# A change to a kernel

A Trainium2 kernel in raw Bass. Each change is traced through the code before it is run; then its result is given, and at the end why.

## The inputs

From the reference program:

~~~python
kernel_name = 'mk_xattn_ffn_d1_seqx_r8_fb1ef3'
~~~

The reference program's inputs, by name, type and shape:

~~~text
x: float32 [16, 128, 128]
ctx_1024: float32 [16, 128, 128]
mask_BxS2_if1: int32 [16, 128]
L0_xattn_Wq: float32 [128, 128]
L0_xattn_Wk: float32 [128, 128]
L0_xattn_Wv: float32 [128, 128]
L0_xattn_Wo: float32 [128, 128]
L0_ffn_wg: float32 [8, 128]
L0_ffn_w1: float32 [8, 256, 128]
L0_ffn_w3: float32 [8, 256, 128]
L0_ffn_w2: float32 [8, 128, 256]
~~~

## The kernel

This version passes the check below. Parts that the changes do not touch are left out, as marked.

~~~python
from contextlib import ExitStack
import numpy as np
import concourse.bass as bass
from concourse import mybir
F32 = mybir.dt.float32
F32R = mybir.dt.float32r
I32 = mybir.dt.int32
ALU = mybir.AluOpType
ACT = mybir.ActivationFunctionType
X = mybir.AxisListType.X
P = 128
B, S, D = 16, 128, 128
H, HD = 16, 8
NG, NJ = 4, 4
R = 32
QB = 4
NQ = B // QB
T = QB * S
E, I = 8, 256
NB = E * I // P
SCALE = float(HD) ** -0.5
NEG = -1.0e9 / SCALE
EPS = 1e-5
SH = 3
CT = 128
ROUTED = 2 * (NQ - 1) * T
FULL_TILES = (ROUTED - E * (CT - 1) + CT - 1) // CT
FIRST_TILES = (ROUTED - E) // CT + E
NT = (2 * B * S - E) // CT + E
NTS = (FULL_TILES, NT - FULL_TILES)
NC = B * S // CT
REG = B * S + CT
RW = D + 1
PAIRS = 2 * B * S
IN_RANGE = "counts are at most the capacity of a region, and the table ends in a minimum with the last row or expert"
XR, GR, YR = 15, 3, 14
def split_constant(v):
    bits = np.float32(v).view(np.uint32)
    hi = np.uint32(bits & np.uint32(0xFFFFF000)).view(np.float32)
    return float(hi), float(np.float32(np.float32(v) - hi))
C_ID, C_CQ, C_CK, C_ONE, C_HEAD, C_BATCH, C_LOW, C_BIAS = 0, 128, 129, 130, 132, 148, 152, 216
C_TRI, C_ALL, C_BASE, C_FULL, C_UPTO, C_IDS, C_STEP, C_TILE = 344, 472, 600, 608, 632, 888, 888 + 2 * B, 904 + 2 * B
C_N = C_TILE + NT
C_PAD, C_END = C_N, C_N + RW
def constants():
    c = np.zeros((P, C_END), np.float32)
    p = np.arange(P)
    r = p % R
    c[:, C_ID:C_ID + P] = np.eye(P)
    c[:, C_CQ] = np.where((r >= 16) & (r < 24), -1.0, np.where((r == 24) | (r == 25), 1.0, 0.0))
    c[:, C_CK] = np.where((r >= 8) & (r < 16), -1.0, 0.0)
    c[:, C_ONE] = (r == 24) | (r == 25)
    for h in range(H):
        c[:, C_HEAD + h] = p % H == h
    for b in range(QB):
        c[:, C_BATCH + b] = (p // H) % QB == b
    for e in range(E):
        c[:, C_LOW + E * e:C_LOW + E * e + e] = 1.0
    c[:, C_TRI:C_TRI + P] = p[:, None] < p[None, :]
    c[:, C_ALL:C_ALL + P] = 1.0
    c[:, C_FULL:C_FULL + NC] = CT * np.arange(NC)
    for e in range(E):
        c[:, C_BASE + e] = REG * e
    for m in range(2 * E):
        c[:, C_UPTO + 2 * E * m:C_UPTO + 2 * E * m + m + 1] = 1.0
        c[:, C_STEP + m] = 0.0 if m == 2 * E - 1 else -(E - 1) * I if m == E - 1 else I
    for b in range(B):
        for k in range(2):
            c[:, C_IDS + 2 * b + k] = (k * B + b) * S + p
    c[:, C_TILE:C_TILE + NT] = np.arange(NT)
    c[:, C_PAD + D] = np.int32(PAIRS).view(np.float32)
    hi, lo = split_constant(NEG)
    for j in range(NJ):
        c[0, C_BIAS + R * j + 24] = hi
        c[0, C_BIAS + R * j + 25] = lo
    return c
WORK_BANKS, STACK_BANKS = (6, 7), (0, 1, 6, 7)
EARLY_FILLS = {4: [("x2T", 0)], 6: [("lg", 0)], 10: [("rk", 0)], 12: [("x2T", 1)], 14: [("lg", 1)], 18: [("rk", 1)]}
LAST_FILLS = {2: [("x2T", 2)], 4: [("lg", 2)], 7: [("rk", 2)], 8: [("cn", 0)]}
WEIGHT_STEPS = {0: [0, 1], 2: [2, 3], 3: [4], 4: [5], 8: [6], 9: [7], 12: [8], 14: [9], 16: [10], 17: [11]}
END_FILLS = [("x2T", NQ - 1), ("lg", NQ - 1), ("rk", NQ - 1), ("cn", 1)]
def last_fills(tick):
    return LAST_FILLS.get(tick, [])
# ... lines 84 to 108 left out
STACKS = [(0, 0), (1, 0), (1, 1), (1, 2), (1, 3), (0, 1), (0, 2), (0, 3)]
NS = len(STACKS)
def stacks(u):
    return sorted(STACKS, reverse=True, key=lambda s: s[0]) if u == 0 else STACKS
def program(nc, x, ctx_in, mask, Wq, Wk, Wv, Wo, wg, w1, w3, w2, consts, xg, ys, out):
    slot, bank_of, turn, uses = slot_order()
    with ExitStack() as stack:
        def sb(name, shape, dt=F32):
            return stack.enter_context(nc.sbuf_tensor(name, shape, dt))
        def sem(name):
            return stack.enter_context(nc.semaphore(name))
        cst = sb("cst", [P, C_N])
# ... lines 121 to 146 left out
        origin = sb("origin", [P, 2 * E + 1])
        ended = sb("ended", [P, 2 * E + 1])
        step = sb("step", [P, 2 * E])
        tab = sb("tab", [P, 2, NT], I32)
        pad = sb("pad", [P, E], I32)
        bias_w = sb("bias_w", [P, P], F32R)
        ones_b = sb("ones_b", [P, QB, P], F32R)
        stats = sb("stats", [P, QB, 6])
        mv = sb("mv", [P, 2 * NQ, QB, 2])
        ve = sb("ve", [P, QB])
        rstd = sb("rstd", [P, 2 * NQ, QB])
        halves = sb("halves", [P, QB])
        x_hi = sb("x_hi", [P, T], F32R)
# ... lines 160 to 164 left out
        st_hi = sb("st_hi", [P, SH, T], F32R)
        st = sb("st", [P, 2, 2, NG, T], F32R)
        bd = sb("bd", [P, 6, NG * NJ * P], F32R)
        m_neg = sb("m_neg", [P, QB * H])
        m_hi = sb("m_hi", [P, QB * H], F32R)
        m_hl = sb("m_hl", [P, 2, QB * H])
        mT = sb("mT", [P, P])
        m_bd = sb("m_bd", [P, H, P], F32R)
        unused = sb("unused", [P, 1])
        big = sb("big", [P, 4, 2048])
        oT = w_nat[:, :, :].rearrange("p (k a) d -> p k (a d)", k=2)
        rz = sb("rz", [P, H])
        on = sb("on", [P, P])
        onT = sb("onT", [P, P])
# ... lines 179 to 188 left out
        def bd_slot(k, n):
            return bd[:, 3 * (1 - k) + n % 3, :].rearrange("p (g j q) -> p g j q", g=NG, j=NJ)
# ... lines 191 to 195 left out
        def sent_rows(q):
            if q == 2:
                return st_hi[:, :, :].bitcast(F32).rearrange("p s t -> p (s t)")[:, 0:2 * QB * RW].rearrange("p (b k c) -> p b k c", b=QB, k=2)
            return rows2[:, q % 3, :, :, :]
        x2s = [cT, ck]
        def routing_scratch(q):
            gt, eq = (x2s[q % 2][:, k * QB * E * E:(k + 1) * QB * E * E].rearrange("p (b e f) -> p b e f", b=QB, e=E) for k in range(2))
            return gt, eq
# ... lines 204 to 218 left out
        bank = [stack.enter_context(nc.psum_tensor(f"bank{k}", [P, 512], F32)) for k in range(8)]
        def work_bank(name):
            return bank[bank_of[name]]
        s1 = bank[0:4]
        s2 = [bank[2], bank[3]]
        ob = [bank[4], bank[5]]
        def s1_ring(u):
            return 2 if u else 4
# ... lines 227 to 253 left out
        setup_ready = sem("setup_ready")
# ... lines 255 to 261 left out
        sthi_ready = sem("sthi_ready")
        bd_cleared = sem("bd_cleared")
        kbd_ready = [sem(f"kbd_ready{k}") for k in range(3)]
        qbd_ready = [sem(f"qbd_ready{k}") for k in range(3)]
        s1_full, max_done = sem("s1_full"), sem("max_done")
        mhl_ready = sem("mhl_ready")
        first_half = sem("first_half")
        mbd_ready = sem("mbd_ready")
        s2_full, prob_ready = sem("s2_full"), sem("prob_ready")
        o_full, oT_ready = sem("o_full"), sem("oT_ready")
        oq_full, on_ready = sem("oq_full"), sem("on_ready")
        on_full, onT_ready = sem("on_full"), sem("onT_ready")
        y_full, x2_done = sem("y_full"), sem("x2_done")
        whi_ready, wlo_ready = sem("whi_ready"), sem("wlo_ready")
# ... lines 276 to 281 left out
        def into_sbuf(name):
            return work_taken[bank_of[name]]
        def taken(engine, name):
            engine.wait_ge(into_sbuf(name), turn[name] + 1)
        def stacks_in(engine, u, is_k):
            for k, (kind, _) in enumerate(stacks(u)):
                if kind == is_k:
                    taken(engine, ("st", u, k))
        def diagonal_in(engine, k, n):
            engine.wait_ge((kbd_ready if k else qbd_ready)[n % 3], 16 * NJ * (n // 3 + 1) - (32 if k and n % 3 == 0 else 0))
            if k and n == 0:
                engine.wait_ge(first_half, 32)
        x_d = x.rearrange("(u b) s d -> u s b d", b=QB)
        out_d = out.rearrange("(u b) s d -> u s b d", b=QB)
        mask_d = mask.rearrange("(u b) s -> u (b s)", b=QB)
        def stack_columns(ws):
            heads = ws[:, :, :, :].rearrange("p k g (j r) -> p (k g j) r", j=NJ)
            return heads[:, :, 0:3 * HD].rearrange("p h (t d) -> p h t d", t=3)
        def three_times(w):
            return w.rearrange("p k (h d) -> p (k h) d", d=HD).unsqueeze(2).to_broadcast([P, 2 * H, 3, HD])
        block = stack.enter_context(nc.Block())
        @block.sync
        def _(sp):
            def load(u):
                sp.dma_start(x_all[:, QB * u:QB * (u + 1), :], x_d[u]).then_inc(in_x[u], 16)
                sp.dma_start(ctxT[:, u, :], ctx_in[u]).then_inc(in_ctx[u], 16)
# ... lines 308 to 316 left out
            def block_diagonal(k, n):
                u, b = divmod(n, QB)
                stacks_in(sp, u, k)
                if n >= 3:
                    sp.wait_ge(s1_full if k else s2_full, NG * (n - 2))
                else:
                    sp.wait_ge(bd_cleared, 3 if k else 6)
                for j in range(2 if k and n == 0 else NJ):
                    rows = slice(R * j, R * (j + 1))
                    sp.dma_start(bd_slot(k, n)[rows, :, j, :].bitcast(F32), st[rows, u % 2, k, :, b * S:(b + 1) * S].bitcast(F32)
                                 ).then_inc((kbd_ready if k else qbd_ready)[n % 3], 16)
            for u in range(NQ + 1):
                if u == NQ:
                    sp.wait_ge(work_full, slot["V", NQ - 1] + 1)
                    sp.wait_ge(ck_ready, NQ)
# ... lines 332 to 341 left out
            def fill_pads():
                sp.wait_ge(pad_ready, 1)
                sp.dma_start(xg[E * REG:E * REG + CT, :], consts[:, C_PAD:C_PAD + RW]).then_inc(padded, 16)
                _, at = nc.values_load_multi_w_load_instructions(pad[0:1, :], [mybir.EngineType.SP], min_val=0, max_val=E * REG - CT,
                                                                 skip_runtime_bounds_check_because=IN_RANGE)
                for row in at:
                    sp.dma_start(xg[bass.ds(row, CT), :], consts[:, C_PAD:C_PAD + RW]).then_inc(padded, 16)
            def open_phase(f):
                if f:
                    fill_pads()
                sp.wait_ge(tab_ready, f + 1)
                _, at = nc.values_load_multi_w_load_instructions(tab[0:1, 0, NTS[0] * f:NTS[0] * f + NTS[f]], [mybir.EngineType.SP],
                                                                 min_val=0, max_val=E * REG, skip_runtime_bounds_check_because=IN_RANGE)
                for q in (range(3) if f == 0 else range(3, NQ)):
                    for k in range(2):
                        sp.wait_ge(sent[q][k], 16 * QB)
                if f:
                    sp.wait_ge(padded, 16 * (E + 1))
                return list(at)
            rows = open_phase(0)
            sp.wait_ge(o_full, 3 * QB)
            for n in range(NT):
                if n == NTS[0]:
                    rows += open_phase(1)
                if n >= XR:
                    sp.wait_ge(t_full, n - XR + 1)
                    sp.wait_ge(ysb_out[(n - XR) % YR], 16 * ((n - XR) // YR + 1))
                sp.dma_start(xt[n % XR], xg[bass.ds(rows[n], CT), :]).then_inc(in_t[n % XR], 16)
            def results_back(count):
                for k in range(YR):
                    sp.wait_ge(ysb_out[k], 16 * ((count - 1 - k) // YR + 1))
# ... lines 373 to 394 left out
        def _(pe):
            def columns(first, last):
                pe.wait_ge(tab_ready, 1 if first < NTS[0] else 2)
                _, at = nc.values_load_multi_w_load_instructions(tab[0:1, 1, first:last], [mybir.EngineType.PE],
                                                                 min_val=0, max_val=(E - 1) * I, skip_runtime_bounds_check_because=IN_RANGE)
                return list(at)
            col = []
            def claim(name):
                if turn[name]:
                    pe.wait_ge(into_sbuf(name), turn[name])
                return work_bank(name)
            def split_product(o, w_parts, m_parts, extra=None):
                pairs = [(w_parts[0], m_parts[0]), (w_parts[0], m_parts[1]), (w_parts[1], m_parts[0])]
                if extra is not None:
                    pairs.append(extra)
                for k, (w, m) in enumerate(pairs):
                    last = nc.tensor.matmul(o, w, m, start=(k == 0), stop=(k == len(pairs) - 1))
                return last
            def transpose4(name, pieces):
                o = claim(name)
                for k, piece in enumerate(pieces):
                    last = nc.tensor.transpose(o[0:piece.shape[1], P * k:P * k + piece.shape[0]], piece,
                                               ident[0:piece.shape[0], 0:piece.shape[0]])
                last.then_inc(work_full, 1)
            pe.wait_ge(in_c, 16)
            def heads_by_query(n):
                pe.wait_ge(oT_ready, n + 1)
                for half in range(2):
                    last = nc.tensor.transpose(ob[n % 2][:, (2 + half) * P:(3 + half) * P], oT[:, n % 2, half * P:(half + 1) * P], ident)
                last.then_inc(oq_full, 1)
            def heads_by_dim(n):
                pe.wait_ge(on_ready, n + 1)
                nc.tensor.transpose(ob[n % 2][:, 0:P], on[:, :], ident).then_inc(on_full, 1)
            def project_out(n):
                pe.wait_ge(onT_ready, n + 1)
                if n == 0:
                    pe.wait_ge(in_wo, 16)
                nc.tensor.matmul(ob[n % 2][:, P:2 * P], onT[:, :], wo_s[:, :], start=True, stop=True).then_inc(y_full, 1)
# ... lines 433 to 455 left out
            def transpose_tokens(u):
                pe.wait_ge(xn_ready, QB * (u + 1))
                transpose4(("xT", u), [xn[:, b, :] for b in range(QB)])
            def transpose_maxima(u):
                pe.wait_ge(mhl_ready, u + 1)
                transpose4(("MT", u), [m_hl[:, :, :].rearrange("p a m -> p (a m)")])
            def context_values(u):
                o = claim(("V", u))
                pe.wait_ge(in_ctx[u], 16)
                if u == 0:
                    pe.wait_ge(in_wv, 16)
                for b in range(QB):
                    last = nc.tensor.matmul(o[:, b * D:(b + 1) * D], ctxT[:, u, b * S:(b + 1) * S], wvT[:, :], start=True, stop=True)
                last.then_inc(work_full, 1)
            def front(u):
# ... lines 471 to 485 left out
                for k, (is_k, g) in enumerate(stacks(u)):
# ... lines 487 to 495 left out
                    if is_k and g == 0:
                        pe.wait_ge(cklo_ready, u + 1)
                        pe.wait_ge(mask_ready, u + 1)
                        if u == 0:
                            pe.wait_ge(setup_ready, 2)
                    parts = (ws_hi[:, is_k, g, :], ws_lo[:, is_k, g, :])
                    if is_k:
# ... lines 503 to 522 left out
            for u in range(NQ + 1):
                front(u)
                for b in range(QB + 1):
                    for g in range(NG):
                        if u >= 1 and b < QB:
                            n = QB * (u - 1) + b
                            k = NG * n + g
                            if g == 0:
                                diagonal_in(pe, 0, n)
                            if k >= 2:
                                pe.wait_ge(prob_ready, k - 1)
                            if k == 0:
                                pe.wait_ge(setup_ready, 3)
                            if b == 0:
                                pe.wait_ge(mbd_ready, NG * (u - 1) + g + 1)
                            nc.tensor.matmul(s2[k % 2][:, :], ones_b[:, b, :],
                                             m_bd[:, NJ * g:NJ * (g + 1), :].rearrange("p h q -> p (h q)"),
                                             start=True, stop=False)
                            nc.tensor.matmul(s2[k % 2][:, :], st[:, (u - 1) % 2, 1, g, b * S:(b + 1) * S],
                                             bd_slot(0, n)[:, g, :, :].rearrange("p j q -> p (j q)"),
                                             start=False, stop=True).then_inc(s2_full, 1)
                        if u < NQ and b >= 1:
                            n = QB * u + b - 1
                            k = NG * n + g
                            if g == 0:
                                if b == 1:
                                    stacks_in(pe, u, 0)
# ... lines 550 to 553 left out
                            nc.tensor.matmul(s1[k % s1_ring(u)][:, :], st[:, u % 2, 0, g, (b - 1) * S:b * S],
                                             bd_slot(1, n)[:, g, :, :].rearrange("p j q -> p (j q)"),
                                             start=True, stop=True).then_inc(s1_full, 1)
                        if u >= 1 and b >= 1 and g == 1:
                            values(QB * (u - 1) + b - 1)
# ... lines 559 to 572 left out
            def turn_tile(n):
                pe.wait_ge(in_t[n % XR], 16 * (n // XR + 1))
                if n >= 2:
                    pe.wait_ge(tlo_ready, n - 1)
                nc.tensor.transpose(tb[n % 2], xt[n % XR][:, 0:D], ident).then_inc(t_full, 1)
            first_high = bd[:, 0:3:2, :]
            first_low = [wt_lo[k].rearrange("p k c -> p (k c)") for k in range(2)]
            second = bd[:, 4:6, :]
            def hidden(n):
                pe.wait_ge(tlo_ready, n + 1)
                if n >= 2:
                    pe.wait_ge(gg_ready, n - 1)
                h = hb[n % 2]
                both = h[:, :].rearrange("p (k i) -> p k i", k=2)
                nc.tensor.matmul(both, t_lo[n % 2], first_high[:, :, bass.ds(col[n], I)], start=True, stop=False)
                nc.tensor.matmul(both, t_hi[n % 2], first_high[:, :, bass.ds(col[n], I)], start=False, stop=False)
                for k in range(2):
                    last = nc.tensor.matmul(h[:, k * I:(k + 1) * I], t_hi[n % 2], first_low[k][:, bass.ds(col[n], I)],
                                            start=False, stop=(k == 1))
                last.then_inc(h_full, 1)
            def turn_hidden(n):
                pe.wait_ge(gg_ready, n + 1)
                if n >= 2:
                    pe.wait_ge(glo_ready, n - 1)
                for c in range(2):
                    last = nc.tensor.transpose(gb[n % 2][:, c * P:(c + 1) * P], gg[n % 2][:, c * P:(c + 1) * P], ident)
                last.then_inc(gT_full, 1)
            def down(n):
                pe.wait_ge(glo_ready, n + 1)
                if n == 0:
                    pe.wait_ge(x2_done, B)
                else:
                    pe.wait_ge(ysb_ready, n)
                o = yb[:, 0:2 * D].rearrange("p (k d) -> p k d", k=2)
                for c in range(2):
                    w = second[:, :, bass.ds(col[n] + c * P, D)]
                    nc.tensor.matmul(o, g_hi[n % GR][:, c * P:(c + 1) * P], w, start=(c == 0), stop=False)
                    last = nc.tensor.matmul(o, g_lo[n % GR][:, c * P:(c + 1) * P], w, start=False, stop=(c == 1))
                last.then_inc(down_done, 1)
# ... lines 612 to 641 left out
        def _(act):
            def copy(o, i):
                return nc.scalar.activation(o, i, ACT.Copy)
            def full(name):
                act.wait_ge(work_full, slot[name] + 1)
# ... lines 647 to 650 left out
            def clear_diagonal(k):
                act.wait_ge(in_c, 16)
                nc.scalar.activation(bd[:, k, :], cst[:, C_ID:C_ID + 1].to_broadcast([P, NG * NJ * P]), ACT.Copy, scale=0.0
                                     ).then_inc(bd_cleared, 1)
            clear_diagonal(0)
            clear_diagonal(1)
            act.wait_ge(in_w, 32)
            act.wait_ge(ws_cleared, 1)
            copy(stack_columns(ws_hi), three_times(w_nat[:, 0:2, :])).then_inc(ws_ready, 1)
            def take_heads(n):
                act.wait_ge(o_full, n + 1)
                if n >= 2:
                    act.wait_ge(oq_full, n - 1)
                copy(oT[:, n % 2, :], ob[n % 2][:, 0:2 * P]).then_inc(oT_ready, 1)
            def take_normalised(n):
                act.wait_ge(on_full, n + 1)
                if n:
                    act.wait_ge(y_full, n)
                copy(onT[:, :], ob[n % 2][:, 0:P]).then_inc(onT_ready, 1)
            def take_weights(k):
                if k == 0:
                    act.wait_ge(in_w13, 32)
                    act.wait_ge(s1_full, NG * B)
                if k == NB // 2:
                    act.wait_ge(in_w2, 16)
                    act.wait_ge(s2_full, NG * (B - 2))
                copy(wt_hi[k // 4][:, 4 * (k % 4):4 * (k % 4) + 4, :].rearrange("p k c -> p (k c)"),
                     raw[k // 4][:, 512 * (k % 4):512 * (k % 4 + 1)]).then_inc(whi_ready, 1)
            def prepare(q):
                full(("x2T", q))
                if q >= 2:
                    act.wait_ge(work_full, slot["lg", q - 2] + 1)
                    act.wait_ge(rows_ready, q - 1)
                copy(x2s[q % 2][:, :], work_bank(("x2T", q))[:, :]).then_inc(into_sbuf(("x2T", q)), 1)
            def squash(q):
                act.wait_ge(dif_ready, q + 1)
                nc.scalar.activation(th[:, :, :], dif[:, :, :], ACT.Tanh, scale=0.5).then_inc(th_ready, 1)
            def next_tokens(u, step):
                if step == 1 and u < NQ:
                    full(("xT", u))
                    copy(x_hi[:, :], work_bank(("xT", u))[:, :]).then_inc(xhi_ready, 1)
                if step == 3 and u < NQ:
                    act.wait_ge(ck_ready, u + 1)
                    copy(ck_hi[:, :], ck[:, :]).then_inc(ckhi_ready, 1)
            next_tokens(0, 3)
            next_tokens(0, 1)
            clear_diagonal(2)
            for u in range(NQ + 1):
# ... lines 699 to 701 left out
                if u < NQ:
# ... lines 703 to 712 left out
                    for k, (is_k, g) in enumerate(stacks(u)):
# ... lines 714 to 716 left out
                        full(("st", u, k))
                        if k >= SH:
                            taken(act, ("st", u, k - SH))
                        elif u:
                            taken(act, ("st", u - 1, NS + k - SH))
                        src = work_bank(("st", u, k))[:, :]
                        if is_k:
                            i = copy(st_hi[:, n % SH, :], src)
                        else:
                            i = nc.scalar.activation(st_hi[:, n % SH, :], src, ACT.Identity, bias=cst[:, C_ONE:C_ONE + 1])
                        i.then_inc(sthi_ready, 1)
                if u == NQ:
                    take_normalised(last_n)
                for b in range(QB + 1 if u else 0):
                    for g in range(NG):
                        if b == QB and u < NQ:
                            next_tokens(u + 1, g)
# ... lines 734 to 748 left out
                        if b < QB:
                            n = QB * (u - 1) + b
                            k = NG * n + g
                            act.wait_ge(s2_full, k + 1)
                            if g == 0 and n >= 2:
                                act.wait_ge(o_full, n - 1)
                            nc.scalar.activation(prob[n % 2][:, NJ * g:NJ * (g + 1), :].rearrange("p h q -> p (h q)"),
                                                 s2[k % 2][:, :], ACT.Exp, scale=SCALE).then_inc(prob_ready, 1)
                        if u == NQ:
                            for k in WEIGHT_STEPS.get(NG * b + g, []):
# ... lines 759 to 767 left out
            def round_tile(n):
                act.wait_ge(t_full, n + 1)
                if n >= 2:
                    act.wait_ge(h_full, n - 1)
                copy(t_hi[n % 2], tb[n % 2]).then_inc(thi_ready, 1)
            def round_hidden(n):
                act.wait_ge(gT_full, n + 1)
                if n >= GR:
                    act.wait_ge(down_done, n - GR + 1)
                copy(g_hi[n % GR], gb[n % 2][:, 0:I]).then_inc(ghi_ready, 1)
            round_tile(0)
            for n in range(NT + 3):
# ... lines 780 to 792 left out
        def _(pool):
            steps = [0]
            def own(ins):
                steps[0] += 1
                ins.then_inc(pool_done, 1)
                pool.wait_ge(pool_done, steps[0])
            def load_mask(u):
                if u:
                    pool.wait_ge(mask_ready, u)
                pool.dma_start(mask_i[:, :], mask_d[u].partition_broadcast(P)).then_inc(in_mask[u], 16)
            load_mask(0)
            nc.gpsimd.memset(halves[:, :], -0.5)
            nc.gpsimd.memset(ws_hi[:, :, :, :].bitcast(F32), 0.0)
            nc.gpsimd.memset(ws_lo[:, :, :, :].bitcast(F32), 0.0).then_inc(ws_cleared, 1)
            def inverse_deviation(m):
                pool.wait_ge(var_ready, m + 1)
                own(nc.gpsimd.tensor_scalar(ve[:, :], mv[:, m, :, 1], EPS, None, ALU.add))
                nc.gpsimd.tensor_tensor(rstd[:, m, :], ve[:, :], halves[:, :], ALU.pow).then_inc(rstd_ready, 1)
            inverse_deviation(0)
            def mask_context(u):
                pool.wait_ge(in_ctx[u], 16)
                pool.wait_ge(mask_ready, u + 1)
                if u:
                    pool.wait_ge(cklo_ready, u)
                nc.gpsimd.tensor_tensor(ck[:, :], ctxT[:, u, :], keep[:, u % 2, :], ALU.mult).then_inc(ck_ready, 1)
            def send(n, k):
                if n % QB:
                    pool.wait_ge(sent[n // QB][k], 16 * (n % QB))
                pool.indirect_dma_start(xg, bass.IndirectOffsetOnAxis(rows_i[:, n, k:k + 1], 0), sent_rows(n // QB)[:, n % QB, k, :],
                                        None, bounds_check=E * REG - CT - 1, oob_is_err=False).then_inc(sent[n // QB][k], 16)
            def send_quartet(q):
                pool.wait_ge(rows_ready, q + 1)
                for m in range(2 * QB):
                    send(QB * q + m // 2, m % 2)
            mask_context(0)
            load_mask(1)
            stacks_in(pool, 0, 1)
            pool.wait_ge(bd_cleared, 3)
            for j in range(2, NJ):
                rows = slice(R * j, R * (j + 1))
                pool.dma_start(bd_slot(1, 0)[rows, :, j, :].bitcast(F32), st[rows, 0, 1, :, 0:S].bitcast(F32)).then_inc(first_half, 16)
            for u in range(NQ + 1):
                if u:
                    taken(pool, ("MT", u - 1))
                    if u >= 2:
                        pool.wait_ge(s2_full, NG * QB * (u - 1))
                    for g in range(NG):
                        nc.gpsimd.tensor_tensor(m_bd[:, NJ * g:NJ * (g + 1), :], mT[:, :].unsqueeze(1).to_broadcast([P, NJ, P]),
                                                cst[:, C_HEAD + NJ * g:C_HEAD + NJ * (g + 1)].unsqueeze(2).to_broadcast([P, NJ, P]),
                                                ALU.mult).then_inc(mbd_ready, 1)
                if u + 1 < NQ:
                    inverse_deviation(u + 1)
                    mask_context(u + 1)
                    if u + 2 < NQ:
                        load_mask(u + 2)
                if u + 1 == NQ:
                    inverse_deviation(NQ)
                    inverse_deviation(NQ + 1)
                    send_quartet(0)
            inverse_deviation(NQ + 2)
            send_quartet(1)
            send_quartet(2)
            inverse_deviation(NQ + 3)
            for n in range(NT):
                pool.wait_ge(ysb_ready, n + 1)
                pool.wait_ge(in_t[n % XR], 16 * (n // XR + 1))
                back = 2 if n < NT - 6 else 4
                if n >= back:
                    pool.wait_ge(ysb_out[(n - back) % YR], 16 * ((n - back) // YR + 1))
                pool.indirect_dma_start(ys, bass.IndirectOffsetOnAxis(xt[n % XR][:, D:RW].bitcast(I32), 0), y_sb[n % YR], None,
                                        bounds_check=PAIRS - 1, oob_is_err=False).then_inc(ysb_out[n % YR], 16)
                if n == 1:
                    send_quartet(NQ - 1)
        @block.vector
        def _(dve):
            steps = [0]
            def mark(ins):
                steps[0] += 1
                ins.then_inc(dve_done, 1)
                return steps[0]
            def own(ins):
                dve.wait_ge(dve_done, mark(ins))
            def full(name):
                dve.wait_ge(work_full, slot[name] + 1)
            marked = [0]
            def row_statistics(n0, b):
                marked[0] = mark(nc.vector.bn_stats(stats[:, b, :], x_all[:, n0 + b, :]))
            def mean_variance(m):
                dve.wait_ge(dve_done, marked[0])
                for b in range(QB):
                    ins = nc.vector.bn_aggr(mv[:, m, b, :], stats[:, b, :])
                    if b < QB - 1:
                        mark(ins)
                ins.then_inc(var_ready, 1)
            def statistics(n0, m):
                for b in range(QB):
                    row_statistics(n0, b)
                mean_variance(m)
            def normalise_batch(n0, m, b):
# ... lines 892 to 899 left out
                if m >= NQ:
                    nc.vector.tensor_scalar(sent_rows(m - NQ)[:, b, :, 0:D], x_all[:, n0 + b, :].unsqueeze(1).to_broadcast([P, 2, D]),
                                            mv[:, m, b, 0:1], rstd[:, m, b:b + 1], ALU.subtract, ALU.mult).then_inc(xn_ready, 1)
                    return
                nc.vector.tensor_scalar(xn[:, b, :], x_all[:, n0 + b, :], mv[:, m, b, 0:1], rstd[:, m, b:b + 1],
                                        ALU.subtract, ALU.mult).then_inc(xn_ready, 1)
            def normalise(n0, m):
                for b in range(QB):
                    normalise_batch(n0, m, b)
            def masks(u, step):
                if step == 0:
                    dve.wait_ge(in_mask[u], 16)
                    if u >= 2:
                        dve.wait_ge(work_full, slot["st", u - 2, NS - 1] + 1)
                        dve.wait_ge(ck_ready, u - 1)
                    marked[0] = mark(nc.vector.tensor_scalar(nokeep[:, u % 2, :], mask_i[:, :], 0, None, ALU.is_equal))
                else:
                    dve.wait_ge(dve_done, marked[0])
                    nc.vector.tensor_scalar(keep[:, u % 2, :], nokeep[:, u % 2, :].bitcast(F32), -1.0, 1.0, ALU.mult, ALU.add
                                            ).then_inc(mask_ready, 1)
            def clear_values(k):
                own(nc.vector.memset(va[k][:, :, :], 0.0))
                v = va[k].rearrange("p (m i j) r -> p m i j r", i=2, j=NJ)
                nc.vector.memset(v[:, :, 0, :, 16:17], 1.0)
                nc.vector.memset(v[:, :, 1, :, 17:18], 1.0).then_inc(va_cleared, 1)
# ... lines 925 to 931 left out
            nc.vector.memset(ended[:, 0:1], 0.0)
            nc.vector.memset(cum[:, 0, :], 0.0).then_inc(setup_ready, 1)
            dve.wait_ge(in_w, 32)
            dve.wait_ge(ws_ready, 1)
            nc.vector.tensor_tensor(stack_columns(ws_lo), three_times(w_nat[:, 0:2, :]), stack_columns(ws_hi).bitcast(F32), ALU.subtract
                                    ).then_inc(ws_ready, 1)
            nc.vector.tensor_copy(bias_w[:, :], cst[:, C_BIAS:C_BIAS + P]).then_inc(setup_ready, 1)
            def ones_b_columns():
                nc.vector.tensor_copy(ones_b[:, :, :], cst[:, C_BATCH:C_BATCH + QB].unsqueeze(2).to_broadcast([P, QB, P])
                                      ).then_inc(setup_ready, 1)
            def context_rest(u):
                dve.wait_ge(ckhi_ready, u + 1)
                nc.vector.tensor_tensor(ck_lo[:, :], ck[:, :], ck_hi[:, :].bitcast(F32), ALU.subtract).then_inc(cklo_ready, 1)
            def take_projection(n):
                dve.wait_ge(y_full, n + 1)
                nc.vector.tensor_tensor(x_all[:, n, :], ob[n % 2][:, P:2 * P], x_all[:, n, :], ALU.add).then_inc(x2_done, 1)
            def normalise_heads(n):
                dve.wait_ge(oq_full, n + 1)
                heads = ob[n % 2][:, 2 * P:4 * P].rearrange("p (m r) -> p m r", r=R)
                own(nc.vector.reciprocal(rz[:, :].rearrange("p (m i) -> p m i", i=2), heads[:, :, 16:18]))
                if n:
                    dve.wait_ge(on_full, n)
                nc.vector.tensor_tensor(on[:, :].rearrange("p (m i d) -> p m i d", i=2, d=HD),
                                        heads[:, :, 0:16].rearrange("p m (i d) -> p m i d", i=2),
                                        rz[:, :].rearrange("p (m i) -> p m i", i=2).unsqueeze(3).to_broadcast([P, 8, 2, HD]),
                                        ALU.mult).then_inc(on_ready, 1)
            def round_maxima():
                own(nc.vector.tensor_copy(m_hi[:, :], m_neg[:, :]))
                nc.vector.tensor_copy(m_hl[:, 0, :], m_hi[:, :].bitcast(F32))
                nc.vector.tensor_tensor(m_hl[:, 1, :], m_neg[:, :], m_hi[:, :].bitcast(F32), ALU.subtract).then_inc(mhl_ready, 1)
            def second_statistics(q):
                dve.wait_ge(x2_done, QB * (q + 1))
                statistics(QB * q, NQ + q)
            def routing_step(q, k):
# ... lines 966 to 981 left out
                if k == 2:
                    for b in range(QB):
                        ins = nc.vector.tensor_tensor(cum[:, QB * q + b + 1, :], cum[:, QB * q + b, :], sel[:, b, :], ALU.add)
                        dve.wait_ge(dve_done, mark(ins))
                    nc.vector.tensor_tensor(ew[:, :, :], sel[:, :, :], lg[:, :, :], ALU.mult).then_inc(sel_ready, 1)
                    dve.wait_ge(sel_ready, q + 1)
                    own(nc.vector.tensor_reduce(lsum[:, :], ew[:, :, :], X, ALU.add))
                    nc.vector.scalar_tensor_tensor(dif[:, :, :], lg[:, :, :], 2.0, lsum[:, :].unsqueeze(2).to_broadcast([P, QB, E]),
                                                   ALU.mult, ALU.subtract).then_inc(dif_ready, 1)
                    own(nc.vector.tensor_scalar(which[:, :, 0, :], rank[:, :, :], 0.0, None, ALU.is_equal))
                    own(nc.vector.tensor_scalar(which[:, :, 1, :], rank[:, :, :], 1.0, None, ALU.is_equal))
            def place_rows(q):
                full(("rk", q))
                ins = nc.vector.tensor_tensor(place[:, :, :], work_bank(("rk", q))[:, 0:QB * E].rearrange("p (b e) -> p b e", e=E),
                                              cst[:, C_BASE:C_BASE + E].unsqueeze(1).to_broadcast([P, QB, E]), ALU.add)
                ins.then_inc(into_sbuf(("rk", q)), 1)
                taken(dve, ("rk", q))
                own(nc.vector.tensor_tensor(spread[:, :, :, :], place[:, :, :].unsqueeze(2).to_broadcast([P, QB, 2, E]), which[:, :, :, :],
                                            ALU.mult))
                own(nc.vector.tensor_reduce(line[:, 0:2 * QB].rearrange("p (b k) -> p b k", k=2), spread[:, :, :, :], X, ALU.add))
                nc.vector.tensor_copy(rows_i[:, QB * q:QB * (q + 1), :].rearrange("p b k -> p (b k)"), line[:, 0:2 * QB]).then_inc(rows_ready, 1)
                dve.wait_ge(rows_ready, q + 1)
            def weigh(q):
                dve.wait_ge(th_ready, q + 1)
                own(nc.vector.tensor_scalar(ew[:, :, :], th[:, :, :], 0.5, 0.5, ALU.mult, ALU.add))
                own(nc.vector.tensor_tensor(spread[:, :, :, :], ew[:, :, :].unsqueeze(2).to_broadcast([P, QB, 2, E]), which[:, :, :, :],
                                            ALU.mult))
                own(nc.vector.tensor_reduce(wgt[:, QB * q:QB * (q + 1), :], spread[:, :, :, :], X, ALU.add))
            upto = cst[:, C_UPTO:C_UPTO + 4 * E * E].rearrange("p (m f) -> p m f", f=2 * E)
            base = cst[:, C_BASE:C_BASE + E]
            def counts(f):
                full(("cn", f))
                nc.vector.tensor_copy(cnt[:, :], work_bank(("cn", f))[:, 0:E]).then_inc(into_sbuf(("cn", f)), 1)
                taken(dve, ("cn", f))
            def tiles_of(out_tiles, first, last, compare):
                c = last - first
                need = x2s[0][:, 0:E * c].rearrange("p (e f) -> p e f", e=E)
                own(nc.vector.tensor_tensor(need, cnt[:, :].unsqueeze(2).to_broadcast([P, E, c]),
                                            cst[:, C_FULL + first:C_FULL + last].unsqueeze(1).to_broadcast([P, E, c]), compare))
                own(nc.vector.tensor_reduce(out_tiles, need, X, ALU.add))
# ... lines 1022 to 1079 left out
            def rest_of_weights(k):
                dve.wait_ge(whi_ready, k + 1)
                if k == NB // 2:
                    dve.wait_ge(s2_full, NG * (B - 1))
                piece = slice(4 * (k % 4), 4 * (k % 4) + 4)
                nc.vector.tensor_tensor(wt_lo[k // 4][:, piece, :].rearrange("p k c -> p (k c)"), raw[k // 4][:, 512 * (k % 4):512 * (k % 4 + 1)],
                                        wt_hi[k // 4][:, piece, :].rearrange("p k c -> p (k c)").bitcast(F32),
                                        ALU.subtract).then_inc(wlo_ready, 1)
            def split_tokens(u):
                full(("xT", u))
                dve.wait_ge(xhi_ready, u + 1)
                nc.vector.tensor_tensor(x_lo[:, :], work_bank(("xT", u))[:, :], x_hi[:, :].bitcast(F32),
                                        ALU.subtract).then_inc(into_sbuf(("xT", u)), 1)
            context_rest(0)
            split_tokens(0)
            ones_b_columns()
            for u in range(NQ + 1):
                if u >= 2:
                    normalise_heads(QB * (u - 1) - 1)
                if u >= 1:
                    full(("MT", u - 1))
                    if u >= 2:
                        dve.wait_ge(mbd_ready, NG * (u - 1))
                    nc.vector.tensor_copy(mT[:, :], work_bank(("MT", u - 1))[:, 0:P]).then_inc(into_sbuf(("MT", u - 1)), 1)
                if u == NQ:
                    take_projection(QB * (u - 1) - 1)
                    second_statistics(2)
                    place_rows(1)
                if u < NQ:
                    if u:
                        context_rest(u)
                    if u >= 2:
                        dve.wait_ge(s1_full, NG * QB * (u - 1))
                        dve.wait_ge(s2_full, NG * QB * (u - 1))
                        for n in range(QB * (u - 1) - 3, QB * (u - 1)):
                            diagonal_in(dve, 1, n)
                            diagonal_in(dve, 0, n)
                    for k, (is_k, g) in enumerate(stacks(u)):
# ... lines 1118 to 1120 left out
                        full(("st", u, k))
                        dve.wait_ge(sthi_ready, n + 1)
                        nc.vector.scalar_tensor_tensor(
                            st[:, u % 2, is_k, g, :], st_hi[:, n % SH, :].bitcast(F32),
                            cst[:, (C_CK if is_k else C_CQ):(C_CK if is_k else C_CQ) + 1],
                            work_bank(("st", u, k))[:, :], ALU.mult, ALU.add).then_inc(into_sbuf(("st", u, k)), 1)
                if u == 0:
                    clear_values(1)
# ... lines 1129 to 1195 left out
            def rest_of_tile(n):
                dve.wait_ge(thi_ready, n + 1)
                nc.vector.tensor_tensor(t_lo[n % 2], tb[n % 2], t_hi[n % 2].bitcast(F32), ALU.subtract).then_inc(tlo_ready, 1)
            def rest_of_hidden(n):
                dve.wait_ge(ghi_ready, n + 1)
                nc.vector.tensor_tensor(g_lo[n % GR], gb[n % 2][:, 0:I], g_hi[n % GR].bitcast(F32), ALU.subtract).then_inc(glo_ready, 1)
            def take_rows(n):
                dve.wait_ge(down_done, n + 1)
                if n >= YR:
                    dve.wait_ge(ysb_out[n % YR], 16 * (n // YR))
                nc.vector.tensor_reduce(y_sb[n % YR], yb[:, 0:2 * D].rearrange("p (k d) -> p d k", k=2), X, ALU.add).then_inc(ysb_ready, 1)
            def gather(b):
                if b >= QB * (NQ - 1):
                    if b % 2 == 0:
                        dve.wait_ge(in_last[b % QB // 2], 32)
                elif b % QB == 0:
                    dve.wait_ge(in_g[b // QB], 32)
                own(nc.vector.scalar_tensor_tensor(acc[b % 2], got[:, 0, b, :], wgt[:, b, 0:1], x_all[:, b, :], ALU.mult, ALU.add))
                ins = nc.vector.scalar_tensor_tensor(o_sb[:, b, :], got[:, 1, b, :], wgt[:, b, 1:2], acc[b % 2], ALU.mult, ALU.add)
                if b % QB == QB - 1 or b == QB * (NQ - 1) + 1:
                    ins.then_inc(o_ready, 1)
# ... lines 1217 to 1249 left out
_INS = ["x", "ctx_1024", "mask_BxS2_if1", "L0_xattn_Wq", "L0_xattn_Wk", "L0_xattn_Wv", "L0_xattn_Wo", "L0_ffn_wg",
        "L0_ffn_w1", "L0_ffn_w3", "L0_ffn_w2"]
def kernel(**inputs):
# ... lines 1253 to 1265 left out
    args = [nc.dram_tensor(name, a.shape, mybir.dt.from_np(a.dtype), kind="ExternalInput").ap() for name, a in arrays.items()]
    out = nc.dram_tensor("out", (B, S, D), F32, kind="ExternalOutput").ap()
    xg = nc.dram_tensor("xg", (E * REG + CT, RW), F32, kind="Internal").ap()
    ys = nc.dram_tensor("ys", (PAIRS, D), F32, kind="Internal").ap()
# ... lines 1270 to 1272 left out
~~~

## The check

Each version is built for the chip and then run in the instruction-level simulator with its race detector on. The run must end, and the outputs must be finite and agree with the reference within bounds. A version can fail by a data race, a semaphore race, a deadlock, NaN or inf, wrong values, a read of memory that it has not written, or a refusal by the build. The simulator fills memory that was never written with NaN and refuses most reads of bytes that still belong to an earlier tile.

## Change 1, to the kernel above

~~~diff
--- before.py
+++ after.py
@@ -13,6 +13,8 @@
 H, HD = 16, 8
 NG, NJ = 4, 4
 R = 32
+USED = 26
+MAX = USED
 QB = 4
 NQ = B // QB
 T = QB * S
@@ -38,8 +40,8 @@
     bits = np.float32(v).view(np.uint32)
     hi = np.uint32(bits & np.uint32(0xFFFFF000)).view(np.float32)
     return float(hi), float(np.float32(np.float32(v) - hi))
-C_ID, C_CQ, C_CK, C_ONE, C_HEAD, C_BATCH, C_LOW, C_BIAS = 0, 128, 129, 130, 132, 148, 152, 216
-C_TRI, C_ALL, C_BASE, C_FULL, C_UPTO, C_IDS, C_STEP, C_TILE = 344, 472, 600, 608, 632, 888, 888 + 2 * B, 904 + 2 * B
+C_ID, C_CQ, C_CK, C_ONE, C_ONE_K, C_LOW, C_BIAS = 0, 128, 129, 130, 131, 132, 196
+C_TRI, C_ALL, C_BASE, C_FULL, C_UPTO, C_IDS, C_STEP, C_TILE = 324, 452, 580, 588, 612, 868, 868 + 2 * B, 884 + 2 * B
 C_N = C_TILE + NT
 C_PAD, C_END = C_N, C_N + RW
 def constants():
@@ -48,12 +50,9 @@
     r = p % R
     c[:, C_ID:C_ID + P] = np.eye(P)
     c[:, C_CQ] = np.where((r >= 16) & (r < 24), -1.0, np.where((r == 24) | (r == 25), 1.0, 0.0))
-    c[:, C_CK] = np.where((r >= 8) & (r < 16), -1.0, 0.0)
+    c[:, C_ONE_K] = (p == MAX) | (p == MAX + 1)
+    c[:, C_CK] = np.where((r >= 8) & (r < 16), -1.0, 0.0) + c[:, C_ONE_K]
     c[:, C_ONE] = (r == 24) | (r == 25)
-    for h in range(H):
-        c[:, C_HEAD + h] = p % H == h
-    for b in range(QB):
-        c[:, C_BATCH + b] = (p // H) % QB == b
     for e in range(E):
         c[:, C_LOW + E * e:C_LOW + E * e + e] = 1.0
     c[:, C_TRI:C_TRI + P] = p[:, None] < p[None, :]
@@ -150,7 +149,6 @@
         tab = sb("tab", [P, 2, NT], I32)
         pad = sb("pad", [P, E], I32)
         bias_w = sb("bias_w", [P, P], F32R)
-        ones_b = sb("ones_b", [P, QB, P], F32R)
         stats = sb("stats", [P, QB, 6])
         mv = sb("mv", [P, 2 * NQ, QB, 2])
         ve = sb("ve", [P, QB])
@@ -168,8 +166,7 @@
         m_neg = sb("m_neg", [P, QB * H])
         m_hi = sb("m_hi", [P, QB * H], F32R)
         m_hl = sb("m_hl", [P, 2, QB * H])
-        mT = sb("mT", [P, P])
-        m_bd = sb("m_bd", [P, H, P], F32R)
+        mT = sb("mT", [P, P], F32R)
         unused = sb("unused", [P, 1])
         big = sb("big", [P, 4, 2048])
         oT = w_nat[:, :, :].rearrange("p (k a) d -> p k (a d)", k=2)
@@ -266,7 +263,7 @@
         s1_full, max_done = sem("s1_full"), sem("max_done")
         mhl_ready = sem("mhl_ready")
         first_half = sem("first_half")
-        mbd_ready = sem("mbd_ready")
+        mrow_ready = [sem(f"mrow_ready{k}") for k in range(3)]
         s2_full, prob_ready = sem("s2_full"), sem("prob_ready")
         o_full, oT_ready = sem("o_full"), sem("oT_ready")
         oq_full, on_ready = sem("oq_full"), sem("on_ready")
@@ -291,6 +288,8 @@
             engine.wait_ge((kbd_ready if k else qbd_ready)[n % 3], 16 * NJ * (n // 3 + 1) - (32 if k and n % 3 == 0 else 0))
             if k and n == 0:
                 engine.wait_ge(first_half, 32)
+        def maxima_in(engine, n):
+            engine.wait_ge(mrow_ready[n % 3], 32 * (n // 3 + 1))
         x_d = x.rearrange("(u b) s d -> u s b d", b=QB)
         out_d = out.rearrange("(u b) s d -> u s b d", b=QB)
         mask_d = mask.rearrange("(u b) s -> u (b s)", b=QB)
@@ -322,7 +321,7 @@
                 else:
                     sp.wait_ge(bd_cleared, 3 if k else 6)
                 for j in range(2 if k and n == 0 else NJ):
-                    rows = slice(R * j, R * (j + 1))
+                    rows = slice(R * j, R * j + USED)
                     sp.dma_start(bd_slot(k, n)[rows, :, j, :].bitcast(F32), st[rows, u % 2, k, :, b * S:(b + 1) * S].bitcast(F32)
                                  ).then_inc((kbd_ready if k else qbd_ready)[n % 3], 16)
             for u in range(NQ + 1):
@@ -529,18 +528,12 @@
                             k = NG * n + g
                             if g == 0:
                                 diagonal_in(pe, 0, n)
+                                maxima_in(pe, n)
                             if k >= 2:
                                 pe.wait_ge(prob_ready, k - 1)
-                            if k == 0:
-                                pe.wait_ge(setup_ready, 3)
-                            if b == 0:
-                                pe.wait_ge(mbd_ready, NG * (u - 1) + g + 1)
-                            nc.tensor.matmul(s2[k % 2][:, :], ones_b[:, b, :],
-                                             m_bd[:, NJ * g:NJ * (g + 1), :].rearrange("p h q -> p (h q)"),
-                                             start=True, stop=False)
                             nc.tensor.matmul(s2[k % 2][:, :], st[:, (u - 1) % 2, 1, g, b * S:(b + 1) * S],
                                              bd_slot(0, n)[:, g, :, :].rearrange("p j q -> p (j q)"),
-                                             start=False, stop=True).then_inc(s2_full, 1)
+                                             start=True, stop=True).then_inc(s2_full, 1)
                         if u < NQ and b >= 1:
                             n = QB * u + b - 1
                             k = NG * n + g
@@ -720,11 +713,8 @@
                         elif u:
                             taken(act, ("st", u - 1, NS + k - SH))
                         src = work_bank(("st", u, k))[:, :]
-                        if is_k:
-                            i = copy(st_hi[:, n % SH, :], src)
-                        else:
-                            i = nc.scalar.activation(st_hi[:, n % SH, :], src, ACT.Identity, bias=cst[:, C_ONE:C_ONE + 1])
-                        i.then_inc(sthi_ready, 1)
+                        one = C_ONE_K if is_k else C_ONE
+                        nc.scalar.activation(st_hi[:, n % SH, :], src, ACT.Identity, bias=cst[:, one:one + 1]).then_inc(sthi_ready, 1)
                 if u == NQ:
                     take_normalised(last_n)
                 for b in range(QB + 1 if u else 0):
@@ -815,6 +805,14 @@
                 if u:
                     pool.wait_ge(cklo_ready, u)
                 nc.gpsimd.tensor_tensor(ck[:, :], ctxT[:, u, :], keep[:, u % 2, :], ALU.mult).then_inc(ck_ready, 1)
+            def maxima_row(n):
+                if n >= 3:
+                    pool.wait_ge(s2_full, NG * (n - 2))
+                else:
+                    pool.wait_ge(bd_cleared, 6)
+                for a in range(2):
+                    pool.dma_start(bd[MAX + a:MAX + a + 1, 3 + n % 3, :].rearrange("p (m q) -> p m q", q=P).bitcast(F32),
+                                   mT[QB * H * a + H * (n % QB):QB * H * a + H * (n % QB + 1), :].bitcast(F32)).then_inc(mrow_ready[n % 3], 16)
             def send(n, k):
                 if n % QB:
                     pool.wait_ge(sent[n // QB][k], 16 * (n % QB))
@@ -829,17 +827,13 @@
             stacks_in(pool, 0, 1)
             pool.wait_ge(bd_cleared, 3)
             for j in range(2, NJ):
-                rows = slice(R * j, R * (j + 1))
+                rows = slice(R * j, R * j + USED)
                 pool.dma_start(bd_slot(1, 0)[rows, :, j, :].bitcast(F32), st[rows, 0, 1, :, 0:S].bitcast(F32)).then_inc(first_half, 16)
             for u in range(NQ + 1):
                 if u:
                     taken(pool, ("MT", u - 1))
-                    if u >= 2:
-                        pool.wait_ge(s2_full, NG * QB * (u - 1))
-                    for g in range(NG):
-                        nc.gpsimd.tensor_tensor(m_bd[:, NJ * g:NJ * (g + 1), :], mT[:, :].unsqueeze(1).to_broadcast([P, NJ, P]),
-                                                cst[:, C_HEAD + NJ * g:C_HEAD + NJ * (g + 1)].unsqueeze(2).to_broadcast([P, NJ, P]),
-                                                ALU.mult).then_inc(mbd_ready, 1)
+                    for n in range(QB * (u - 1), QB * (u - 1) + 3):
+                        maxima_row(n)
                 if u + 1 < NQ:
                     inverse_deviation(u + 1)
                     mask_context(u + 1)
@@ -848,6 +842,9 @@
                 if u + 1 == NQ:
                     inverse_deviation(NQ)
                     inverse_deviation(NQ + 1)
+                if u:
+                    maxima_row(QB * u - 1)
+                if u + 1 == NQ:
                     send_quartet(0)
             inverse_deviation(NQ + 2)
             send_quartet(1)
@@ -936,9 +933,6 @@
             nc.vector.tensor_tensor(stack_columns(ws_lo), three_times(w_nat[:, 0:2, :]), stack_columns(ws_hi).bitcast(F32), ALU.subtract
                                     ).then_inc(ws_ready, 1)
             nc.vector.tensor_copy(bias_w[:, :], cst[:, C_BIAS:C_BIAS + P]).then_inc(setup_ready, 1)
-            def ones_b_columns():
-                nc.vector.tensor_copy(ones_b[:, :, :], cst[:, C_BATCH:C_BATCH + QB].unsqueeze(2).to_broadcast([P, QB, P])
-                                      ).then_inc(setup_ready, 1)
             def context_rest(u):
                 dve.wait_ge(ckhi_ready, u + 1)
                 nc.vector.tensor_tensor(ck_lo[:, :], ck[:, :], ck_hi[:, :].bitcast(F32), ALU.subtract).then_inc(cklo_ready, 1)
@@ -1092,14 +1086,14 @@
                                         ALU.subtract).then_inc(into_sbuf(("xT", u)), 1)
             context_rest(0)
             split_tokens(0)
-            ones_b_columns()
             for u in range(NQ + 1):
                 if u >= 2:
                     normalise_heads(QB * (u - 1) - 1)
                 if u >= 1:
                     full(("MT", u - 1))
                     if u >= 2:
-                        dve.wait_ge(mbd_ready, NG * (u - 1))
+                        for n in range(QB * (u - 1) - 3, QB * (u - 1)):
+                            maxima_in(dve, n)
                     nc.vector.tensor_copy(mT[:, :], work_bank(("MT", u - 1))[:, 0:P]).then_inc(into_sbuf(("MT", u - 1)), 1)
                 if u == NQ:
                     take_projection(QB * (u - 1) - 1)
~~~

### Trace

1. Hunks in order.
 - Adds `USED = 26`, `MAX = 26`.
 - Repacks the constant columns: drops C_HEAD and C_BATCH, adds C_ONE_K, and changes C_CK.
 - Drops `ones_b` and `m_bd`; `mT` becomes F32R.
 - Replaces `mbd_ready` with three `mrow_ready` semaphores and adds `maxima_in`.
 - The `bd` diagonal copies on SP and Pool shrink from 32 to 26 rows.
 - PE drops the ones matmul; the second-score matmul now starts its group.
 - ACT uses Identity with a bias for both stack kinds.
 - Pool gains `maxima_row` DMAs from `mT` into `bd` partitions 26 and 27, three early and one late per quartet.
 - DVE drops `ones_b_columns`, and its wait before `mT` becomes three `maxima_in`.

2. Columns. ID 0–127, then 128, 129, 130, 131; LOW 132–195 (64); BIAS 196–323 (128); TRI 324–451; ALL 452–579; BASE 580–587; FULL from 588 needs 16 and has 24; UPTO 612–867 (256); IDS 868–899; STEP 900–915; TILE 916. Nothing overlaps. C_ONE_K is set before C_CK adds it.

3. Does the K stack hold 1 in rows 26 and 27? The projection columns cover 24 of each 32 rows, the weights elsewhere are memset to 0, and `C_BIAS` fills only rows 24 and 25 of each group. So src is 0 there. `st_hi` = 0 + 1, and DVE gives `st_hi * C_CK + src` = 1·1 + 0 = 1. For the other groups (58, 59 and so on) C_ONE_K is 0, so those rows are 0. The mask rows 24 and 25 have bias 0 and factor 0, as before. The Identity bias is a per-partition pointer operand, which the Trainium skill allows for ACTIVATE.

4. Does the new single matmul give the old sum? Head h occupies columns `(g j q)`, flat h·128 + q. `mT` row 64a + 16b + h holds part a of the maximum for batch b and head h; the removed masks `p % H == h` and `(p // H) % QB == b` imply the same layout. For n = 6 the source rows are 32–47 and 96–111, and they land in partitions 26 and 27 as 16 × 128 = 2048 values. With stationary rows of 1, every context position receives hi + lo. The removed matmul summed the same two rows. `start=True` on the remaining matmul sets up its whole 512-column bank; without it stale sums would be added. Values agree.

5. Are rows 26–31 of each group, no longer copied, defined? `clear_diagonal` writes all partitions of a slot through scale 0.0. Three printed calls cover slots 0–2; those for 3–5 are in omitted lines, but SP's wait `bd_cleared, 6` shows that six are counted. For the first scores the Q stationary has zeros in 26 and 27, and K slots hold zeros there. Rows 28–31 stay zero.

6. Overlap between SP and Pool in one slot? SP writes partitions 32j to 32j+25; Pool writes 26 and 27. The sets are disjoint, so no order between them is needed.

7. Slot reuse. `maxima_row(n)` targets `bd[:, 3 + n % 3]`, which is `bd_slot(0, n)`. For n = 0..2 it waits `bd_cleared` 6; for n = 3 it waits `s2_full` 4, all four groups of batch 0; n = 15 waits 52, batch 12 done. PE reads only after `maxima_in`. The write-after-read closes. The later expert weights in slots 4 and 5 are gated by `s2_full`, which follows the last maxima read there.

8. Can `mrow_ready` be met by the wrong increments? Two DMAs of 16 each make 32 per batch. Batch 3 shares semaphore 0 with batch 0 and waits for 64. Its issue follows `s2_full` 4, and PE raised that only after waiting for 32. So at most one batch is in flight per semaphore; partial counts of both cannot reach 32 before both finish. This meets the Trainium skill's rule that only the full DMA count shows landed data.

9. `mT` lifetime. Pool reads after `taken(pool, ("MT", u - 1))`. Before the next overwrite at u = 2, DVE waits for batches 1, 2, 3: semaphores 1, 2 at 32 and semaphore 0 at 64, which includes batch 0. At u = 4 it waits for 9, 10, 11; semaphore 2's value for 11 covers 8. No read remains open. At u = 1 there is nothing earlier to protect.

10. Operands. DMA accepts partition 26 as a start; the compute engines never address it alone. Source and destination are both bitcast to F32, so there is no cast. The destination has shape [1, 16, 128] and the source [16, 128]: equal counts and identical 128-element runs. The slowest non-1 dims are both 16. Whether the builder wants equal rank is not shown, so no refusal follows. The DVE copy writes F32R into `mT`, giving rounded values as the removed `m_bd` product did.

11. Cycles: does the late `maxima_row(QB * u - 1)` close one? At u = 1 Pool issues rows 0, 1, 2, then waits in `inverse_deviation(2)` and `mask_context(2)`, then issues row 3 after `s2_full` 4. PE needs row 3 only at b = 3, after its work for b = 0..2. So the DVE statistics and masks for the next quartet must not need work that PE issues at or after b = 3. Those DVE steps are in omitted lines. `context_rest(u)` is printed early in the iteration and supplies `cklo_ready`. Three slots are filled ahead, so PE has twelve ticks of progress meanwhile. At u = 3 the waits are for statistics of quartets 0 and 1; `EARLY_FILLS` transposes x2T 1 at tick 12, the first tick needing row 11, which suggests that DVE prepares that quartet beforehand. No printed line shows a cycle. At u = 4 rows 12–15 have nothing between them; row 15 waits `s2_full` 52, batch 12, whose row is already sent.

12. Removed counts. `setup_ready` loses its third increment, and the printed wait for 3 goes with it; the wait for 2 remains satisfied by cum and bias_w. Every printed `mbd_ready`, `ones_b` and `m_bd` use is gone. Pool's first-half copies keep two increments, so 32 is still right.

13. Weighing. No printed line yields a fault. The riskiest new access is the Pool write of rows 26 and 27 into a slot PE has used, closed by `pool.wait_ge(s2_full, NG * (n - 2))`. The remaining uncertainty is the late row behind Pool's statistics waits, then the rank of the DMA operands. The forecast is a pass, with a hang as the main alternative.

Verdict before the run: it passes the check (chance of passing: 71 in 100).

### Result

The version deadlocked.

~~~text
DeadlockException: Deadlock detected!
simulate(): machine quiescent with 13 timeline(s) still parked — deadlock:
  Core 0: DVE waits for PL, PL waits for PE, PE waits for DVE.
  Core 0: DVE is stuck at I-5464 (TensorCopy, kernel.py:895): rstd_ready (Sem186) is 6 and must be >= 7. PL I-4521 (TensorTensor, kernel.py:800) would add 1, but comes 3 instructions after I-4516, where PL is stuck; 1 more instruction would add to it.
  Core 0: PL is stuck at I-4516 (DMACopy, kernel.py:814): s2_full (Sem207) is 51 and must be >= 52. PE I-1674 (Matmult, kernel.py:534) would add 1, but comes 5 instructions after I-1668, where PE is stuck; 12 more instructions would add to it.
  Core 0: PE is stuck at I-1668 (EventSemaphore, just before kernel
~~~

## Trying a fix

DVE waits for `rstd_ready` 7, which `inverse_deviation(NQ + 2)`, m = 6, supplies. Pool is held before it in `maxima_row(15)`: 4 · (15 − 2) = 52, and `s2_full` is 51. The missing matmul is k = 51, batch 12, g = 3. The message is cut before it names PE's wait; likely it is the fill `("x2T", 2)` that `LAST_FILLS` puts at tick 2, which needs quartet 2 normalised and so the seventh `rstd`. The line `maxima_row(QB * u - 1)`, run at u = 4 ahead of the inverse deviation after the loop, closes the cycle. At u = 3 the printed order already puts `inverse_deviation(NQ)` and `inverse_deviation(NQ + 1)` first. The repair must supply m = 6 before row 15 waits, but after rows 12 to 14; moving that call keeps the slot guard on `s2_full`.

~~~diff
--- before.py
+++ after.py
@@ -843,9 +843,10 @@
                     inverse_deviation(NQ)
                     inverse_deviation(NQ + 1)
+                if u == NQ:
+                    inverse_deviation(NQ + 2)
                 if u:
                     maxima_row(QB * u - 1)
                 if u + 1 == NQ:
                     send_quartet(0)
-            inverse_deviation(NQ + 2)
             send_quartet(1)
             send_quartet(2)
~~~

Rows 12 to 14 wait for at most `s2_full` 48, which PE reaches in the previous iteration. The moved call then needs `second_statistics(2)`, which printed DVE code runs before the stuck point. DVE can normalise, PE can pass tick 3 and raise 52, and row 15 goes out well before tick 12. The order of `rstd_ready` increments is unchanged. The remaining risk is a later race or wrong value that the deadlock hid; a pass is expected. Chance of passing: 88 in 100.

The patched version passed the check.

The run confirms that moving `inverse_deviation(NQ + 2)` ahead of row 15 breaks the ring; it was not run on a chip. This cures the fault and keeps all of change 1. The try's "but after rows 12 to 14" is not shown to be needed: no run put the call earlier. That PE's wait is the `("x2T", 2)` fill rests on left-out lines.

## Why change 1 failed

The code decides: each queue waits in order, so a wait holds back whatever stands behind it, here a step that the awaited engine needs. In the original kernel, Pool's only `s2_full` wait at `u = 4` is `NG * QB * (u - 1)` = 48, met by batches 0 to 11. The Trainium skill names unsatisfiable semaphore waits as a usual cause of hangs, so a chip would hang too.

The trace in hindsight. Step 11 asked the right question and closed it wrongly. It wrote "At u = 4 rows 12–15 have nothing between them; row 15 waits `s2_full` 52, batch 12, whose row is already sent". That is true, but it assumed that PE needs only the maxima rows to finish batch 12, and it looked between the rows rather than after row 15. Its "PE has twelve ticks of progress meanwhile" was written of `u = 1` and does not carry over to the last pass.

The printed code pointed there: `LAST_FILLS = {2: [("x2T", 2)], ...}`, `second_statistics(2)` at `u == NQ` on DVE, the `tensor_scalar` that reads `rstd[:, m, b:b + 1]`, and `inverse_deviation(NQ + 2)` behind the new wait on Pool. Step 11 used `EARLY_FILLS` for `u = 3` but did not apply `LAST_FILLS` to `u = 4`. Step 13 did name a hang as the main alternative, but it saw the late row behind Pool's statistics waits; here a statistics step stood behind the late row. The patched version puts that step in front.

To carry over. When a change adds a wait on another engine's progress to an in-order queue, list what that queue issues after the wait, and check whether the awaited engine needs any of it first, itself or through another engine as here through DVE, above all in the last trip, where the fill schedule differs.
